# A change to a kernel

A Trainium2 kernel in Tile. Each change is traced through the code before it is run; then its result is given, and at the end why.

## The inputs

The reference program's inputs, by name, type and shape:

~~~text
x: float32 [8, 128, 512]
itok_B_2_6: int32 [8]
itok_B_3_7: int32 [8]
itok_Bx16_0_63: int32 [8, 16]
itok_B_207_1644: int32 [8]
itok_B_0_7: int32 [8]
L0_cond_W_gate: float32 [1376, 512]
L0_cond_W_up: float32 [1376, 512]
L0_cond_W_down: float32 [512, 1376]
L0_cond_A_gate: float32 [1, 16, 16, 512]
L0_cond_B_gate: float32 [1, 16, 1376, 16]
L0_cond_A_up: float32 [1, 16, 16, 512]
L0_cond_B_up: float32 [1, 16, 1376, 16]
L0_cond_A_down: float32 [1, 16, 16, 1376]
L0_cond_B_down: float32 [1, 16, 512, 16]
L0_ffn_base_W: float32 [512, 512]
L0_ffn_router_W: float32 [8, 512]
L0_ffn_lora_A: float32 [8, 512, 16]
L0_ffn_lora_B: float32 [8, 16, 512]
L1_cond_A: float32 [8, 512, 16]
L1_cond_B: float32 [8, 16, 512]
L1_ffn_A: float32 [8, 16, 512]
L1_ffn_B: float32 [8, 512, 16]
L1_ffn_Wr: float32 [8, 512]
L1_ffn_br: float32 [8]
L2_cond_Wq: float32 [4096, 512]
L2_cond_Wk: float32 [1024, 512]
L2_cond_Wv: float32 [1024, 512]
L2_cond_Wo: float32 [512, 4096]
L2_cond_q_norm_w: float32 [128]
L2_cond_k_norm_w: float32 [128]
L2_cond_k_cache: float32 [64, 32, 8, 128]
L2_cond_v_cache: float32 [64, 32, 8, 128]
L2_ffn_W: float32 [512, 512]
L2_ffn_b: float32 [512]
L2_ffn_A: float32 [512, 32]
L2_ffn_Bmat: float32 [32, 512]
L2_ffn_LiMEs: float32 [8, 32]
L3_cond_W: float32 [512, 512]
L3_cond_Wr: float32 [8, 512]
L3_cond_A: float32 [8, 16, 512]
L3_cond_B: float32 [8, 512, 16]
L3_ffn_A_w: float32 [512, 512]
L3_ffn_B_w: float32 [512, 512]
L3_ffn_Wq_w: float32 [16, 512]
L3_ffn_keys: float32 [64, 16]
~~~

## The kernel

This version passes the check below. Parts that the changes do not touch are left out, as marked.

~~~python
import itertools
import math
from contextlib import ExitStack
from types import SimpleNamespace
import concourse.bass as bass
import concourse.tile as tile
from concourse import bass_isa, mybir
from concourse._compat import with_exitstack
F32 = mybir.dt.float32
I32 = mybir.dt.int32
AF = mybir.ActivationFunctionType
ALU = mybir.AluOpType
AX = mybir.AxisListType
PSUM = bass.MemoryType.PSUM
P = 128
NB = 8
NT = NB * P
D = 512
# ... lines 19 to 22 left out
HQ, HK, HD = 32, 8, 128
L = 512
LK = L + P
NQ = 8
GK = HK // NQ
REP = HQ // HK
# ... lines 29 to 40 left out
def forward(ctx: ExitStack, tc: tile.TileContext, a: dict, out: bass.AP):
    nc = tc.nc
    pe, act, dve, pool, sp = nc.tensor, nc.scalar, nc.vector, nc.gpsimd, nc.sync
    def mm(o, lhsT, rhs, start, stop):
        pe.matmul(o, lhsT, rhs, start=start, stop=stop)
    const = ctx.enter_context(tc.tile_pool(name="const", bufs=1))
# ... lines 47 to 55 left out
        nc.dram_tensor(n, shape, F32, kind="Internal").ap()
        for n, shape in (("w3_turned", (D, D)), ("wB3_turned", (D, P)), ("A2_turned", (32, D)))
# ... lines 58 to 68 left out
        nc.dram_tensor(n, (rows_, P), F32, kind="Internal").ap() for n, rows_ in (("AdT", FF), ("wb1T", D))
    )
    c0 = ExitStack()
    w0 = c0.enter_context(tc.tile_pool(name="w0", bufs=1))
    cg = ExitStack()
    st = cg.enter_context(tc.tile_pool(name="st", bufs=2))
    def gate_weights(f, by=sp, parts=(slice(0, DC),)):
        fw = min(P, FF - f * P)
        fs = slice(f * P, f * P + fw)
# ... lines 78 to 83 left out
    for c in range(DC):
        for t in (slice(0, 256), slice(256, 512)) if c == 0 else (slice(0, 512),):
            sp.dma_start(x[:, c, t], a["xT"][c * P : (c + 1) * P, t])
        if c == 0:
            first = gate_weights(0, act, (slice(0, 1), slice(1, 2), slice(2, DC)))
# ... lines 89 to 108 left out
    def of_partition(name, l, scalar, op, r=None):
        t = const.tile([P, 1], F32, tag=name, name=name)
        if r is None:
# ... lines 112 to 119 left out
    ident = const.tile([P, P], F32, tag="ident", name="ident")
# ... lines 121 to 142 left out
    dve.tensor_scalar(ident, ramp, part, None, ALU.is_equal)
# ... lines 144 to 160 left out
    kvrow = {
        what: const.tile([P, NQ, NB * 4], I32, tag="kvrow_" + what, name="kvrow_" + what) for what in "vk"
    }
    def tables():
# ... lines 165 to 174 left out
        for what, order in (("v", "p (b c j) -> p b c j"), ("k", "p (b j c) -> p b c j")):
            selp = w0.tile([P, NB, 4, 4], F32, tag="selp", name="selp_" + what)
# ... lines 177 to 182 left out
            page = const.tile([P, NB * 4], F32, tag="page", name="page_" + what)
            yield dve.tensor_reduce(page.rearrange("p (b c) -> p b c", c=4), selp, AX.X, ALU.add)
            yield dve.tensor_scalar(page, page, 32.0, p_mod32, ALU.mult, ALU.add)
            for qd in range(NQ):
                yield dve.tensor_scalar(kvrow[what][:, qd, :], page, float(NQ), float(qd), ALU.mult, ALU.add)
    def load_small(dst_pool, name, shape, src, tag=None, bufs=None):
        kw = {} if bufs is None else {"bufs": bufs}
        t = dst_pool.tile(shape, F32, tag=tag or name, name=name, **kw)
        sp.dma_start(t, src)
# ... lines 192 to 195 left out
    def experts(tag, wmr, topk, mult, bias, wB, base, yT, evac, mid_of=None, width=136):
        M, E, T = {}, {}, {}
# ... lines 198 to 202 left out
        def mids(g, bank):
            m = sm.tile([P, HB, width], F32, tag="mid", name=f"mid_{tag}_{g}")
            for j in range(HB // 2):
                ps = bank([P, 2, width], f"midp_{tag}_{g}_{j}")
                for i in range(2):
                    t0 = (g * HB + 2 * j + i) * P
                    ops = operands(slice(t0, t0 + P))
                    for k, (l, r) in enumerate(ops):
                        mm(ps[:, i, :], l, r, k == 0, k == len(ops) - 1)
                act.copy(m[:, 2 * j : 2 * j + 2, :], ps)
            M[g] = m
        def route(g):
            n8 = [P, HB, 8]
            lg = M[g][:, :, 128:136]
            if bias is not None:
# ... lines 218 to 252 left out
        def mix(g, bank):
            pt = bank([P, HB, P], f"midTp_{tag}_{g}")
            for i in range(HB):
                pe.transpose(pt[:, i, :], E[g][:, i, :], ident)
            T[g] = sm.tile([P, 512], F32, tag="midT", name=f"midT_{tag}_{g}")
            act.copy(T[g], pt.rearrange("p i t -> p (i t)"))
        def outs(g, os, bank):
            tok = slice(g * 512, (g + 1) * 512)
            for o in os:
                ps = bank([P, 512], f"eo_{tag}_{g}_{o}")
                if base is not None:
                    for c in range(DC):
                        mm(ps, base[:, c, o * P : (o + 1) * P], yT[:, c, tok], c == 0, False)
                mm(ps, wB[:, o * P : (o + 1) * P], T[g], base is None, True)
# ... lines 267 to 283 left out
    with c0:
# ... lines 285 to 293 left out
        for _ in range(5):
# ... lines 295 to 298 left out
        def turned_by_parts(h):
            spare = h[:, NF - 2 : NF, :].rearrange("p f t -> p (f t)")
            half = 672
            for cols in (slice(0, half), slice(half, FF)):
# ... lines 303 to 317 left out
        def loaded(src, n, name, tag):
            k = n // P
            r = w0.tile([P, (n + P - 1) // P, P], F32, tag=tag, name=name)
            kept(sp.dma_start(r[:, 0:k, :], src[0 : k * P].rearrange("(f p) r -> p f r", p=P)))
            if n % P:
                kept(sp.dma_start(r[: n - k * P, k, :], src[k * P : n]))
            return r
        def transposed(t, n, name, tag=None):
            k = (n + P - 1) // P
            r = w0.tile([P, k, P], F32, tag=tag or name, name=name)
            for q in range(0, k, 4):
# ... lines 329 to 331 left out
                for i in range(m):
                    w = min(P, n - (q + i) * P)
                    pe.transpose(ps[:w, i, :], t[:, (q + i) * P : (q + i) * P + w], ident)
                act.copy(r[:, q : q + len(full), :], ps[:, 0 : len(full), :])
                if len(full) < m:
                    w = n - (q + m - 1) * P
                    act.copy(r[:w, q + m - 1, :], ps[:w, m - 1, :])
            return r
        def quarter(j):
            return slice(j * NT // 4, (j + 1) * NT // 4)
        def slot(j):
            return slice(j * 32, (j + 1) * 32)
# ... lines 344 to 400 left out
        def gates_by_seven(f, A, meanwhile):
            fw = min(P, FF - f * P)
            fs = slice(f * P, f * P + fw)
# ... lines 404 to 410 left out
            for g in range(TG):
# ... lines 412 to 416 left out
                kept(act.copy(p1, one[:, 0]))
# ... lines 418 to 431 left out
            for (W, t), at in (((Bg, tgm), ((0, 0), (1, 1))), ((Bu, tum), ((2, 0), (1, 0)))):
                for g in range(TG):
                    for i, (k, h_) in enumerate(at):
                        j = 2 * g + i
                        mmq(B[g][k][:, h_], W[slot(j), fs], t[slot(j), :], False, True)
            for g, (one, two, six, p1, u, _, _, _) in enumerate(B):
# ... lines 438 to 445 left out
        def lora_gates(f, banks):
            fw = min(P, FF - f * P)
            fs = slice(f * P, f * P + fw)
            for k, (B, t) in enumerate(((Bg, tgm), (Bu, tum))):
# ... lines 450 to 458 left out
        def down_loaded():
            for k in range(2):
                os_ = slice(2 * k * P, (2 * k + 2) * P)
# ... lines 462 to 469 left out
        def last_loaded():
            wl.append([wd[k][:, NF - 1, :] for k in range(2)])
            both = w0.tile([P, 2, D], F32, tag="Bu", name="wl_12")
            ends = [w0.tile([P, 2 * P], F32, tag=t, name=f"wl_3_{t}") for t in ("tgm", "tum")]
            wl.extend([[both[:, i, 2 * k * P : (2 * k + 2) * P] for k in range(2)] for i in range(2)])
            wl.append(ends)
            for t, h_ in ((both[:, 0], slice(0, D)), (both[:, 1], slice(0, D)), (ends[0], slice(0, 2 * P)), (ends[1], slice(2 * P, D))):
                kept(sp.dma_start(t[:LAST], a["WdT"][(NF - 1) * P : FF, h_]))
            for q, t, h_ in ((1, both[:, 0], slice(0, D)), (2, both[:, 1], slice(0, D)), (3, ends[0], slice(0, 2 * P)), (3, ends[1], slice(2 * P, D))):
# ... lines 479 to 500 left out
        kept = tc.keep_in_program_order
# ... lines 502 to 526 left out
        def weights_turned():
            for n in range(0, len(late_weights), 2):
                ts = []
                for i, (src, _) in enumerate(late_weights[n : n + 2]):
                    t = w0.tile([P, 2, D], F32, tag=("Ad", "Bg")[i], name=f"late_{n + i}")
                    m = math.prod(src.shape[1:])
                    first = t[:, 0, :m]
                    kept(sp.dma_start(first if len(src.shape) == 2 else first.rearrange("p (c j) -> p c j", j=src.shape[2]), src))
# ... lines 535 to 540 left out
        def ranks_to_ranks(wb1T):
# ... lines 542 to 544 left out
            act.copy(w11, ps)
        tdm = w0.tile([P, NT // 4], F32, tag="tdm", name="tdm")
        def lora_down(AdT):
# ... lines 548 to 553 left out
            for j in range(4):
                act.copy(h[LAST:, NF - 1, quarter(j)], tdm[slot(j), :])
        class Down:
# ... lines 557 to 567 left out
            def begin(self):
                a11, b11 = AW[self.k][0], HB_[self.g][0]
                self.into(self.even[:, 0], a11, b11, True)
                kept(act.copy(self.p1, self.even[:, 0]))
# ... lines 572 to 587 left out
            def out(self):
                for (i, j), ps in self.c.items():
                    y = y0[:, 2 * self.k + i, quarter(2 * self.g + j)]
                    if (i, j) == (0, 0):
                        act.copy(y, ps)
# ... lines 593 to 610 left out
        h_sums(1, st.tile([P, 3, NH, NT // 4], F32, tag="hs", name="hs_1", bufs=1), HB_.append)
# ... lines 612 to 628 left out
    psa = ExitStack()
    with psa:
        c2 = psa.enter_context(ExitStack())
        ps_ = psa.enter_context(tc.tile_pool(name="psa", bufs=2, space=PSUM, reuse_waits="tile"))
# ... lines 633 to 637 left out
        att = attention(tc, a, x, ident, lens, kvrow, part, ww, wop, ypool, sums, rot, eps, ps_, c2, chunks, mm)
# ... lines 639 to 642 left out
        def adapt(g):
            tok = slice(g * 512, (g + 1) * 512)
# ... lines 645 to 671 left out
        kept = nc.dram_tensor("kept_x", (P, DC, NT), F32, kind="Internal").ap()
# ... lines 673 to 679 left out
        def end_of(in_order):
            return ending(
                tc, a, out, x, ident, bias3, experts, late,
# ... lines 683 to 685 left out
        y2, end = att.run(late, end_of, bank, lambda: sp.dma_start(kept, x))
# ... lines 687 to 691 left out
        end.layer2(y2, bank, do=range(NB - 2, NB))
# ... lines 693 to 710 left out
    with tc.If(redo > 0):
        sp.dma_start(x, kept)
        y2 = attention_any(tc, a, x, ident, lens, kvrow, part, ww, wop, ypool, eps, rows, chunks, mm)
        with ExitStack() as c3:
# ... lines 715 to 720 left out
            end = ending(
                tc, a, out, x, ident, bias3, experts, late,
# ... lines 723 to 733 left out
def attention(tc, a, x, ident, lens, kvrow, part, ww, wop, ypool, sums, rot, eps, psa, c2, chunks, mm):
    nc = tc.nc
    pe, act, dve, pool, sp = nc.tensor, nc.scalar, nc.vector, nc.gpsimd, nc.sync
# ... lines 737 to 752 left out
    for m in ("k", "q"):
        ws = ap.tile([P, NB, HD], F32, tag="ts" + m, name="ts" + m)
        wx = ap.tile([P, NB, HD], F32, tag="tx" + m, name="tx" + m)
        for dst, w, tr in ((ws, straight[m], "cos"), (wx, crossed[m], "sin")):
            for i in range(2):
                h = slice(i * 64, (i + 1) * 64)
# ... lines 759 to 767 left out
    kvp = c2.enter_context(tc.tile_pool(name="kvp", bufs=2))
    wk = c2.enter_context(tc.tile_pool(name="wk", bufs=2))
# ... lines 770 to 772 left out
    S = {n: {} for n in range(len(steps))}
    turned, turned_new = (
        nc.dram_tensor("turned_" + name, (len(steps), 4, 32, 4, m, 32), F32, kind="Internal").ap()
# ... lines 776 to 779 left out
    def kept(i):
        return tc.keep_in_program_order(i) if running or i.ins.engine == pool.engine else i
    def pair(n):
        p = steps[n][1]
        return slice(2 * p, 2 * p + 2)
# ... lines 785 to 795 left out
    KW = HD + HW
# ... lines 797 to 809 left out
        for _ in ops:
            pass
    def gather(n, what):
        qd, p = steps[n]
        t = []
        for j in range(2):
            if what == "k":
                d = kvp.tile([P, 4, HD], F32, tag="kn", name=f"kn_{n}_{j}")
            else:
                d = vals[n % 2 * 2 + j]
            for c in range(4):
                i = (2 * p + j) * 4 + c
                kept(pool.indirect_dma_start(
                    out=d[:, c, :], out_offset=None, in_=kc if what == "k" else vc,
                    in_offset=bass.IndirectOffsetOnAxis(ap=kvrow[what][:, qd, i : i + 1], axis=0),
                ))
            t.append(d)
        S[n][what + "c"] = t
# ... lines 828 to 851 left out
            S[n]["A"], ops = combine(
                wk.tile([P, 4, 2, P], F32, tag=tag, name=f"xs_{n}", **({"bufs": 1} if tag == "xs" else {})), *parts
            )
        return ops
    def seven(A, B, name, u, two, out2, out4, c11, c12, c21, c22, at):
        a11, a12, a22, s1, s2, s3, s4 = A
        b11, b21, b22, t1, t2, t3, t4 = B
        n = u.shape[2]
        def now(where):
            if where in at:
                at[where]()
        def into(o, l, r, start):
            for c in range(2):
                kept(pe.matmul(
                    o, l[:, c, :], r[:, c, :], start=start and c == 0, stop=c == 1, skip_group_check=True
                ))
        one = psa.tile([P, n], F32, tag="mm", name=f"{name}_one", bufs=3)
        p6, p5, fresh = two()
        six = psa.tile([P, n], F32, tag="mm", name=f"{name}_six", bufs=3)
        into(one, a11, b11, True)
        kept(act.copy(u[:, 0], one))
        now("one")
        into(p6, s2, t2, True)
        now("six")
        into(p5, s1, t1, fresh)
        kept(dve.tensor_tensor(u[:, 1], p6, u[:, 0], ALU.add))
        now("u1")
        kept(dve.tensor_tensor(u[:, 2], p5, u[:, 1], ALU.add))
        now("u2")
        into(six, s3, t3, True)
        c22(six, u[:, 2])
        now("c22")
        into(one, a12, b21, False)
        c11(one)
        now("c11")
        into(p5, s4, b22, False)
        c12(p5, u[:, 1])
        now("c12")
        into(six, a22, t4, False)
        c21(six, u[:, 1])
        out2(u[:, 1])
        out4(u[:, 2])
    def nothing(_):
        pass
    def project(n, at={}):
        q = wk.tile([P, 2, REP, HD], F32, tag="q", name=f"q_{n}", bufs=1)
        k = wk.tile([P, 2, 1, HD], F32, tag="k", name=f"k_{n}", bufs=1)
        def places(j, i):
            heads = q[:, j, 2 * i : 2 * i + 2, :].rearrange("p h d -> p (h d)")
            if i:
                return (heads, slice(0, HW)), (vals[n % 2 * 2 + j][:, 4, :], slice(HW, KW))
            return (heads, slice(HD, KW)), (k[:, j, 0, :], slice(0, HD))
        def put(j, i):
            def f(ps, u):
                for to, here in places(j, i):
                    kept(dve.tensor_tensor(to, ps[:, here], u[:, here], ALU.add))
            return f
        def copied(ps):
            for to, here in places(0, 0):
                kept(act.copy(to, ps[:, here]))
        S[n].update(q=q, k=k, ssq=wk.tile([P, 2, REP + 1], F32, tag="ssq", name=f"ssq_{n}"))
        def two():
            p6 = psa.tile([P, KW], F32, tag="st", name=f"q_six_{n}", bufs=3)
            return p6, psa.tile([P, KW], F32, tag="mm", name=f"q_five_{n}", bufs=3), True
        seven(
            S[n]["A"], W[steps[n][0]].B, f"q_{n}",
            wk.tile([P, 3, KW], F32, tag="u", name=f"uq_{n}", bufs=1), two, nothing, nothing,
            copied, put(0, 1), put(1, 0), put(1, 1), at,
        )
    def squares(n, m, j, heads):
        for i in heads:
            sq = wk.tile([P, HD], F32, tag="sq", name=f"sq{m}_{n}_{j}_{i}", bufs=1)
            col = i if m == "q" else REP
            kept(act.activation(sq, S[n][m][:, j, i, :], AF.Square, accum_out=S[n]["ssq"][:, j, col : col + 1]))
    def squared(n):
        s = S[n]
        sq = wk.tile([P, 2 * REP + 2, HD], F32, tag="kt", name=f"sq_{n}", bufs=1)
        for v, here, to in (
            (s["q"][:, 1], slice(0, REP), s["ssq"][:, 1, 0:REP]), (s["k"][:, :, 0], slice(REP, REP + 2), s["ssq"][:, :, REP])
        ):
# ... lines 932 to 943 stand in the diff
                    to = u[:, b, :, lo : lo + 64]
                    kept(pool.tensor_tensor(
                        to, t[:, b, :, hi : hi + 64],
                        wx[:, b, lo : lo + 64].unsqueeze(2).to_broadcast(list(to.shape)), ALU.mult,
                    ))
            def straight_terms():
                kept(dve.tensor_tensor(r, t, ws.unsqueeze(2).to_broadcast(full), ALU.mult))
            S[n]["r" + m] = r, u
            return straight_terms
        S[n]["both"] = both
        terms("q", S[n]["q"], REP)()
        return terms("k", S[n]["k"], 1)
    def rotated(n):
        for m in "qk":
            r, u = S[n]["r" + m]
            kept(dve.tensor_tensor(r, r, u, ALU.add))
    def roots(n):
        s = S[n]
        s["rs"] = rs = wk.tile([P, 2, REP + 1], F32, tag="rs", name=f"rs_{n}")
        if n < 2:
            kept(pool.tensor_scalar(rs, s["ssq"], 1.0 / HD, EPS_RMS, ALU.mult, ALU.add))
            kept(pool.tensor_tensor(rs, rs, half, ALU.pow))
        else:
            kept(act.activation(rs, s["ssq"], AF.Sqrt, bias=eps, scale=1.0 / HD))
    def normed(n):
        s = S[n]
        r, rs = s["rq"][0], s["rs"]
        if n > 1:
            kept(dve.reciprocal(rs, rs))
        kept(dve.tensor_tensor(r, r, rs[:, :, 0:REP].unsqueeze(3).to_broadcast([P, 2, REP, HD]), ALU.mult))
    def turn_cached(n):
        s = S[n]
        t = wk.tile([P, 4, 8, 32], F32, tag="kt", name=f"kt_{n}", bufs=1)
        for j in range(2):
            kept(dve.transpose(
                t[:, :, 4 * j : 4 * j + 4, :], s["kc"][j].rearrange("p c (b d) -> p b c d", b=4)
            ))
        s["kT"] = wk.tile([P, 4, 8, 32], F32, tag="kT", name=f"kT_{n}")
        written(turned[n], t)
        return lambda: kept(sp.dma_start(s["kT"], turned[n].rearrange("b i a m d -> (b i) a m d")))
    def written(dst, t, by=(sp,)):
        for q in range(4):
# ... lines 986 to 1019 stand in the diff
        s["pT", j] = pT = wk.tile([P, NC, REP, P], F32, tag="pT", name=f"pT_{n}_{j}")
# ... lines 1021 to 1028 stand in the diff
                **(
                    dict(bias=hide[:, b, c : c + 1]) if c < 4
                    else dict(bias=0.0, scale=s["rs"][:, j, REP : REP + 1])
                ),
            ))
            for f in then.get(c, ()):
                f()
    def added(n, j):
        t, u = (wk.tile([P, REP * P], F32, tag=f"part{k}{j * (k == 0)}", name=f"part{k}_{n}_{j}", bufs=1) for k in range(2))
        c = [S[n]["pT", j][:, k, :, :].rearrange("p i t -> p (i t)") for k in range(NC)]
        S[n]["part", j] = t
        for o, l, r in ((t, c[0], c[1]), (u, c[2], c[3]), (t, t, u), (t, t, c[4])):
            kept(dve.tensor_tensor(o, l, r, ALU.add))
            yield
    def summed(n, j):
        s = S[n]
        if j == 0:
            s["rows"] = wk.tile([P, 4, 2, REP * 4], F32, tag="rows", name=f"rows_{n}", bufs=1)
        t = wk.tile([P, REP * 4, 32], F32, tag="part10", name=f"partT_{n}_{j}", bufs=1)
        kept(dve.transpose(t, s["part", j].rearrange("p (b d) -> p b d", d=32)))
        kept(dve.tensor_reduce(s["rows"][:, 0, j, :], t, AX.X, ALU.add))
    def inverted(n, meanwhile):
        rows = S[n]["rows"].rearrange("p g j b -> p g (j b)")
        for g in range(1, 4):
            kept(act.copy(rows[0:32, g, :], rows[32 * g : 32 * g + 32, 0, :]))
        meanwhile()
        r = wk.tile([32, 2, 32], F32, tag="inv", name=f"inv_{n}", bufs=1)
        kept(dve.tensor_reduce(r[:, 0, :], rows[0:32].rearrange("p g c -> p c g"), AX.X, ALU.add))
        kept(dve.reciprocal(r[:, 0, :], r[:, 0, :]))
        kept(dve.transpose(r[:, 1, :], r[:, 0, :]))
        S[n]["R"] = R = wk.tile([P, 2, REP, P], F32, tag="R", name=f"R_{n}", bufs=1)
        here = sums[2 * n : 2 * n + 2, :].rearrange("j c -> (j c)")
        kept(sp.dma_start(here.rearrange("(c a) -> c a", a=32), r[:, 1, :]))
        kept(sp.dma_start(R.rearrange("p j i t -> p (j i t)"), here.partition_broadcast(P)))
    def mix(n, j):
        v, pT = vals[n % 2 * 2 + j], S[n]["pT", j]
        S[n]["av", j] = ps = psa.tile([P, REP * P], F32, tag="av", name=f"av_{n}_{j}")
        for c in range(NC):
            kept(pe.matmul(
                ps, v[:, c, :], pT[:, c, :, :].rearrange("p i t -> p (i t)"), start=c == 0, stop=c == NC - 1,
                skip_group_check=True,
            ))
            yield
    def divided(n):
        S[n]["oT"] = late[0].tile([P, 2, REP, P], F32, tag="oT", name=f"oT_{n}")
        for j in range(2):
            oT, R = (t[:, j].rearrange("p i t -> p (i t)") for t in (S[n]["oT"], S[n]["R"]))
            kept(dve.tensor_tensor(oT, S[n]["av", j], R, ALU.mult))
    def outputs(n):
        oT = S[n]["oT"]
        S[n]["oA"], ops = combine(
            late[0].tile([P, 4, 2, P], F32, tag="os", name=f"os_{n}"),
            *(oT[:, j, 2 * h : 2 * h + 2, :] for j in range(2) for h in range(2)),
        )
        return ops
    def leave(n, at={}):
        qd, p = steps[n]
        A = S[n]["oA"]
        y2 = Y[0]
        def y(j, i):
            return y2[:, 2 * p + j, i * HW : (i + 1) * HW]
        def put(j, i):
            return lambda ps, u=None: kept(dve.tensor_tensor(y(j, i), ps, y(j, i), ALU.add))
        by = dve if n + 1 == len(steps) else pool
        def to_last(u):
            kept(by.tensor_tensor(y(1, 1), u, y(1, 1), ALU.add))
        def to_middle(u):
            t = y2[:, 2 * p : 2 * p + 2, :].rearrange("p j d -> p (j d)")[:, HW : 3 * HW]
            t = t.rearrange("p (k d) -> p k d", k=2)
            kept(by.tensor_tensor(t, t, u.unsqueeze(1).to_broadcast([P, 2, HW]), ALU.add))
        def two():
            t = psa.tile([P, 2, HW], F32, tag="mm", name=f"wo_two_{n}", bufs=3)
            return t[:, 0], t[:, 1], False
        seven(
            A, WO[qd].B, f"wo_{n}", wk.tile([P, 3, HW], F32, tag="u", name=f"uo_{n}", bufs=1), two, to_middle, to_last,
            put(0, 0), put(0, 1), put(1, 0), put(1, 1), at,
        )
    Y = []
    def scratch(shape, name):
        return wk.tile(shape, F32, tag="pT", name=name)
# ... lines 1109 to 1145 left out
    def run(pool_, end_of, bank, keep):
# ... lines 1147 to 1156 left out
        end, prepared = None, iter(())
# ... lines 1158 to 1160 left out
        for n, (qd, p) in enumerate(steps):
# ... lines 1162 to 1243 left out
def rotary(tc, rp, tp, lens, part, rows, kept):
# ... lines 1245 to 1247 left out
    norms = {n: rows(n + "_norm", HD, tp) for n in "qk"}
    shape = [P, NB, 64]
    pos = rp.tile([P, NB], F32, tag="pos", name="pos")
    trig = {n: rp.tile(shape, F32, tag=n, name=n) for n in ("sin", "cos")}
    straight, crossed = (
        {n: rp.tile([P, HD], F32, tag=f"{t}_{n}", name=f"{t}_{n}") for n in "qk"} for t in ("ws", "wx")
# ... lines 1254 to 1282 left out
def attention_any(tc, a, x, ident, lens, kvrow, part, ww, wop, ypool, eps, rows, chunks, mm):
    nc = tc.nc
    pe, act, dve, pool, sp = nc.tensor, nc.scalar, nc.vector, nc.gpsimd, nc.sync
    y2 = ypool.tile([P, NB, D], F32, tag="y", name="y2a")
    with ExitStack() as c2:
        rp = c2.enter_context(tc.tile_pool(name="rp", bufs=1))
        psa = c2.enter_context(tc.tile_pool(name="psa", bufs=2, space=PSUM))
        with tc.tile_pool(name="ra", bufs=1) as tp:
# ... lines 1291 to 1295 left out
        with tc.tile_pool(name="kpos_i", bufs=1) as tp:
# ... lines 1297 to 1300 left out
        kvp = c2.enter_context(tc.tile_pool(name="kvp", bufs=2))
        wk = c2.enter_context(tc.tile_pool(name="wk", bufs=2))
# ... lines 1303 to 1305 left out
        def rope(src, n, nh, tabs, tag):
            s4 = src.rearrange("p (h d) -> p h d", d=HD)
# ... lines 1308 to 1341 left out
        def gather(qd, b):
            kn = kvp.tile([P, 4, GK * HD], F32, tag="kn", name=f"kn_{qd}_{b}", bufs=1)
            vn = kvp.tile([P, 4, GK * HD], F32, tag="vn", name=f"vn_{qd}_{b}")
            for c in range(4):
                off = bass.IndirectOffsetOnAxis(ap=kvrow[:, qd, b * 4 + c : b * 4 + c + 1], axis=0)
                pool.indirect_dma_start(out=kn[:, c, :], out_offset=None, in_=kc, in_offset=off)
# ... lines 1348 to 1350 left out
            return kn, vn
        def project(qd, b):
            wkv, wq = W[qd]
            kn, vn = gather(qd, b)
            tok = slice(b * P, (b + 1) * P)
# ... lines 1356 to 1376 left out
            ps = psa.tile([P, 512], F32, tag="mm", name=f"kv_{id_}")
# ... lines 1378 to 1380 left out
            act.copy(kv, ps[:, 0 : 2 * nk])
            squares(kv[:, 0:nk], GK, GQ, f"k_{id_}")
            qs = []
            for g in range(GK):
                ps = psa.tile([P, 512], F32, tag="mm", name=f"q_{id_}_{g}")
# ... lines 1386 to 1388 left out
                act.copy(t, ps)
# ... lines 1390 to 1404 left out
            qs = [rope(t, "q", REP, tabs["q"], f"q_{id_}_{g}") for g, t in enumerate(qs)]
            return dict(id=id_, qs=qs, k=k2, kn=kn, vn=vn, kv=kv, mask=mask, nrs=nrs)
        def turn(s):
            id_ = s["id"]
            kT = wk.tile([P, GK, LK], F32, tag="kT", name=f"kT_{id_}")
            ps = psa.tile([P, GK, P], F32, tag="mm", name=f"kTn_{id_}")
            for g in range(GK):
                pe.transpose(ps[:, g, :], s["k"][:, g, :], ident)
            dve.tensor_copy(kT[:, :, L:LK], ps)
            qT = []
            for g in range(GK):
                ps = psa.tile([P, 512], F32, tag="mm", name=f"kTc_{id_}_{g}")
                for c in range(4):
                    pe.transpose(ps[:, c * P : (c + 1) * P], s["kn"][:, c, g * HD : (g + 1) * HD], ident)
                dve.tensor_copy(kT[:, g, 0:L], ps)
                ps = psa.tile([P, 512], F32, tag="mm", name=f"qTp_{id_}_{g}")
                for i in range(REP):
                    pe.transpose(ps[:, i * P : (i + 1) * P], s["qs"][g][:, i, :], ident)
                t = wk.tile([P, REP * P], F32, tag="qT", name=f"qT_{id_}_{g}", bufs=4)
                act.copy(t, ps)
                qT.append(t)
            s.update(qT=qT, kT=kT)
        def scores(s, g, i, id_):
            sc = psa.tile([P, LK], F32, tag="sc", name=f"sc_{id_}", bufs=3)
            lhsT = s["qT"][g][:, i * P : (i + 1) * P]
            mm(sc[:, 0:L], lhsT, s["kT"][:, g, 0:L], True, True)
            mm(sc[:, L:LK], lhsT, s["kT"][:, g, L:LK], True, True)
            return sc
        def softmax(s, g, i, sc, pT, id_):
# ... lines 1434 to 1443 left out
            for c in range(LK // P):
                pe.transpose(sc[:, c * P : (c + 1) * P], neg[:, c * P : (c + 1) * P], ident)
            src = sc.rearrange("p (c t) -> p c t", t=P)
            if i % 2:
                act.copy(pT[:, :, i, :], src)
            else:
                dve.tensor_copy(pT[:, :, i, :], src)
        def mix(s, qd, b, g, pT, id_):
            ps = psa.tile([P, 512], F32, tag="mm", name=f"av_{id_}")
# ... lines 1453 to 1457 left out
            act.copy(oT, ps)
            ps = psa.tile([P, 512], F32, tag="mm", name=f"wo_{id_}")
# ... lines 1460 to 1483 left out
        for n, (qd, b) in enumerate(steps):
# ... lines 1485 to 1502 left out
def ending(
    tc, a, out, x, ident, bias3, experts, early, tile_of_w2, tile_of_aw, room, chunks, mm, late_turned, kept=lambda i: i
):
    nc = tc.nc
    pe, act, dve, pool, sp = nc.tensor, nc.scalar, nc.vector, nc.gpsimd, nc.sync
# ... lines 1508 to 1511 left out
    def half(g):
        return slice(g * 512, (g + 1) * 512)
    def slot(j):
        return slice(j * 32, (j + 1) * 32)
    def mmq(o, lhsT, rhs, start, stop):
        return pe.matmul(o, lhsT, rhs, start=start, stop=stop, skip_group_check=True)
    def small(name, shape, src):
        t = early.tile(shape, F32, tag=name, name=name)
        kept(sp.dma_start(t, src))
# ... lines 1521 to 1535 left out
    def prepare(bank, room):
        A2T = room([32, D], "A2T")
        kept(sp.dma_start(A2T, late_turned[2]))
        for _ in range(3):
            yield
        ps = bank("mm", [P, DC, 8], "alp")
        for c in range(DC):
            kept(pe.matmul(ps[:, c, :], A2T[:, c * P : (c + 1) * P], LiT, start=True, stop=True))
        kept(act.copy(WH[:, :, 8:16], ps))
# ... lines 1545 to 1551 left out
    def turn(y2, b, bank):
        if not Y2T:
            Y2T.append(early.tile([P, DC, NT], F32, tag="yT", name="y2T"))
        ps = bank("mm", [P, DC, P], f"y2T_{b}")
        for c in range(DC):
            pe.transpose(ps[:, c, :], y2[:, b, c * P : (c + 1) * P], ident)
        (act.copy if b % 2 else dve.tensor_copy)(Y2T[0][:, :, b * P : (b + 1) * P], ps)
    def quarter(q):
        return slice(q * NT // 4, (q + 1) * NT // 4)
    def low(bank):
        ps = bank("mm", [P, NT // 4], "z2")
# ... lines 1563 to 1565 left out
        act.copy(zq, ps)
    def anchors(bank, meanwhile):
        ps = bank("mm", [P, P], "hdT")
# ... lines 1569 to 1574 left out
        ps = bank("mm", [P, NA, 32], "hd")
        pe.transpose(ps.rearrange("p q e -> p (q e)"), hdT, ident)
# ... lines 1577 to 1593 left out
    def routing():
        n8 = [P, NA, 8]
        def new(name, shape=n8):
            return sm.tile(shape, F32, tag="r_" + name, name=name + "2")
# ... lines 1598 to 1635 left out
    def gains(bank):
        p = Z["p"]
        pt = bank("mm", [P, NA, P], "pT2")
        for i in range(NA):
            pe.transpose(pt[:8, i, :], p[:, i, :], ident)
        pT = L3.w3.tile([8, NA * P], F32, tag="pT", name="pTs2")
        act.copy(pT, pt[:8].rearrange("p i t -> p (i t)"))
# ... lines 1643 to 1656 left out
    def delta(tags, bank):
        zp, Bm = Z["zp"], L3.Bm
        for i, tag in enumerate(tags):
# ... lines 1660 to 1669 left out
    def open3(w3, ex_sm):
        def load(name, shape, src):
            t = w3.tile(shape, F32, tag=name, name=name)
            sp.dma_start(t, src)
# ... lines 1674 to 1692 left out
    def copied(shape, name, ps, dst=None):
        t = L3.w3.tile(shape, F32, tag=name, name=name) if dst is None else dst
        act.copy(t, ps)
        return t
    def fold_scores(bank):
        ps = bank("mm", [P, D], "qwp")
# ... lines 1699 to 1701 left out
        ps = bank("mm", [P, P], "qbp")
# ... lines 1703 to 1706 left out
        ps = bank("mm", [P, DC, NE], "fkp")
# ... lines 1708 to 1710 left out
        ps = bank("mm", [P, NE], "gkp")
# ... lines 1712 to 1730 left out
    class Seven:
# ... lines 1732 to 1742 left out
        def begin(self):
            self.into(self.even[:, 0], self.A[0], self.B[0], True)
            act.copy(self.p1, self.even[:, 0])
# ... lines 1746 to 1758 left out
    S = {}
# ... lines 1760 to 1765 left out
    def fold_ranks(bank):
        L3.F = L3.w3.tile([P, DC, D], F32, tag="F3", name="F3")
        tw = room("o7", [P, 2, 4, 2, P], "W3s")
        for k in range(2):
# ... lines 1770 to 1772 left out
            for (i, j), (ps, more) in f.c.items():
                t = L3.F[:, 2 * k + i, j * 256 : (j + 1) * 256]
                if more is None:
                    act.copy(t, ps)
# ... lines 1777 to 1780 left out
        ps = bank("mm", [P, D], "gp")
# ... lines 1782 to 1786 left out
        M, T = L3.steps[4:]
        w3 = L3.w3
        n64 = [P, HB, NE]
        ps = bank("mm", n64, f"sc3_{g}")
        for i in range(HB):
            mm(ps[:, i, :], T[g][:, i * P : (i + 1) * P], L3.GK, True, True)
        def new(name, shape=n64):
# ... lines 1794 to 1818 left out
    def ranks(g, bank):
        T = L3.steps[5]
        NG = NE // 2
        for k in range(HB // 2):
# ... lines 1823 to 1825 left out
            for i in range(2):
                b = 2 * k + i
                zg = L3.w3.tile([P, 512], F32, tag="zg", name=f"zg_{g}_{b}", bufs=4)
                for j in range(2):
                    ps, more = f.c[i, j]
                    part = slice(j * 256, (j + 1) * 256)
                    mmq(ps, T[g][:, b * P : (b + 1) * P], L3.G[:, part], False, True)
                    if more is not None:
# ... lines 1834 to 1842 left out
    def turned(g, bank):
        for i in range(HB):
            b = g * HB + i
            ps = bank("mm", [P, DC, P], f"zT3_{b}")
            for c in range(DC):
                pe.transpose(ps[:, c, :], G3[b][:, c * P : (c + 1) * P], ident)
            act.copy(L3.zgT[:, :, b * P : (b + 1) * P], ps)
# ... lines 1850 to 1854 left out
    def last(g, k):
        f = S["o", g, k]
        f.go_on()
        for (i, j), (ps, more) in reversed(f.c.items()):
            o = 2 * k + i
            tok = slice(g * 512 + j * 256, g * 512 + (j + 1) * 256)
            t = x[:, o, tok]
            if more is not None:
                dve.tensor_tensor(t, t, more, ALU.add)
        for ij in ((1, 1), (0, 1), (0, 0), (1, 0)):
            ps = f.c[ij][0]
            o = 2 * k + ij[0]
            tok = slice(g * 512 + ij[1] * 256, g * 512 + (ij[1] + 1) * 256)
# ... lines 1868 to 1988 left out
~~~

## The check

Each version is built for the chip and then run in the instruction-level simulator with its race detector on. The run must end, and the outputs must be finite and agree with the reference within bounds. A version can fail by a data race, a semaphore race, a deadlock, NaN or inf, wrong values, a read of memory that it has not written, or a refusal by the build. The simulator fills memory that was never written with NaN and refuses most reads of bytes that still belong to an earlier tile. Tile gives a tile its slot at its first write; tiles of one tag take their slots in the order in which the code first writes them, while other ready work may be reordered; a deadlock over slots is found when the kernel is built.

## Change 1, to the kernel above

~~~diff
--- before.py
+++ after.py
@@ -932,12 +932,12 @@
             kept(dve.tensor_tensor(sq[:, here], v, v, ALU.mult))
             kept(dve.tensor_reduce(to, sq[:, here], AX.X, ALU.add))
     def rotate(n):
-        both = wk.tile([P, 2 * REP + 2, HD], F32, tag="r", name=f"r_{n}", bufs=1)
-        views = {"q": both[:, 0 : 2 * REP], "k": both[:, 2 * REP :]}
+        both = wk.tile([P, 2, REP + 1, HD], F32, tag="r", name=f"r_{n}", bufs=1)
+        views = {"q": both[:, :, 0:REP], "k": both[:, :, REP:]}
         def terms(m, t, nh):
             full = [P, 2, nh, HD]
             ws, wx = (w[:, pair(n), :] for w in tabs[m])
-            r = views[m].rearrange("p (j h) d -> p j h d", j=2)
+            r = views[m]
             u = wk.tile(full, F32, tag="v" + m, name=f"v{m}_{n}", bufs=1)
             for b in ((slice(0, 1), slice(1, 2)) if nh > 1 else (slice(0, 2),)):
                 for lo, hi in ((0, 64), (64, 0)):
@@ -986,34 +986,34 @@
             kept(by[q % len(by)].dma_start(dst[:, :, q].rearrange("b i m d -> i b m d"), t[32 * q : 32 * q + 32]))
     def turn(n, by=(sp,)):
         s = S[n]
-        m = 2 * REP
-        t = wk.tile([P, 4, m + 2, 32], F32, tag="kt", name=f"qkt_{n}", bufs=1)
-        done = kept(dve.transpose(t, s["both"].rearrange("p m (b d) -> p b m d", b=4)))
-        s["qT"] = wk.tile([P, 4, m, 32], F32, tag="qT", name=f"qT_{n}", bufs=1)
-        s["kn"] = wk.tile([P, 2, 4, 32], F32, tag="kTn", name=f"kTn_{n}", bufs=1)
+        m = REP + 1
+        t = wk.tile([P, 4, 2 * m, 32], F32, tag="kt", name=f"qkt_{n}", bufs=1)
+        done = kept(dve.transpose(t, s["both"].rearrange("p j m (b d) -> p b (j m) d", b=4)))
+        new_turned(n)
         written(turned_new[n], t, by)
         return done
+    def new_turned(n):
+        S[n]["qk"] = [
+            wk.tile([P, 4, REP + 1, 32], F32, tag=f"qk{j}", name=f"qk_{n}_{j}", bufs=1) for j in range(2)
+        ]
     def turn_at_once(n):
         s = S[n]
-        m = 2 * REP
-        s["qT"] = qT = wk.tile([P, 4, m, 32], F32, tag="qT", name=f"qT_{n}", bufs=1)
-        s["kn"] = kn = wk.tile([P, 2, 4, 32], F32, tag="kTn", name=f"kTn_{n}", bufs=1)
-        for h in (slice(0, REP), slice(REP, m), slice(m, m + 2)):
-            k = h.stop - h.start
-            ps = psa.tile([P, k, P], F32, name=f"turned_{n}_{h.start}", **(
+        new_turned(n)
+        for j, hs in ((0, range(REP)), (1, range(REP)), (None, None)):
+            k = 2 if j is None else REP
+            ps = psa.tile([P, k, P], F32, name=f"turned_{n}_{j}", **(
                 dict(tag="av") if n == 0 and k == REP else dict(tag="st", bufs=3)
             ))
             for i in range(k):
-                kept(pe.transpose(ps[:, i, :], s["both"][:, h.start + i, :], ident))
-            to = qT[:, :, h, :].rearrange("p a m t -> p m a t") if k == REP else kn
-            kept(act.copy(to, ps.rearrange("p m (a t) -> p m a t", t=32)))
+                kept(pe.transpose(ps[:, i, :], s["both"][:, i, REP, :] if j is None else s["both"][:, j, i, :], ident))
+            for to, i in ((s["qk"][j][:, :, 0:REP], slice(0, REP)),) if j is not None else (
+                (s["qk"][i][:, :, REP:], slice(i, i + 1)) for i in range(2)
+            ):
+                kept(act.copy(to.rearrange("p a m t -> p m a t"), ps[:, i].rearrange("p m (a t) -> p m a t", t=32)))
     def fetch(n):
-        s = S[n]
-        m = 2 * REP
         src = turned_new[n].rearrange("b i a m d -> (b i) a m d")
-        kept(sp.dma_start(s["qT"], src[:, :, 0:m, :]))
-        for j in range(2):
-            kept(sp.dma_start(s["kn"][:, j], src[:, :, m + j, :]))
+        for j, t in enumerate(S[n]["qk"]):
+            kept(sp.dma_start(t, src[:, :, j * (REP + 1) : (j + 1) * (REP + 1), :]))
     def weigh(n, j, then={}):
         s = S[n]
         b = 2 * steps[n][1] + j
@@ -1021,8 +1021,8 @@
         for c in range(NC):
             ps = psa.tile([P, REP * P], F32, tag="st", name=f"st_{n}_{j}_{c}", bufs=3)
             kept(pe.matmul(
-                ps, s["kT"][:, c, 4 * j : 4 * j + 4, :] if c < 4 else s["kn"][:, j],
-                s["qT"][:, :, REP * j : REP * (j + 1), :].rearrange("p a i t -> p i a t"), start=True, stop=True,
+                ps, s["kT"][:, c, 4 * j : 4 * j + 4, :] if c < 4 else s["qk"][j][:, :, REP, :],
+                s["qk"][j][:, :, 0:REP, :].rearrange("p a i t -> p i a t"), start=True, stop=True,
             ))
             kept(act.activation(
                 pT[:, c, :, :].rearrange("p i t -> p (i t)"), ps, AF.Exp,
~~~

### Trace

1. The diff, in order.
   - `rotate`: tag "r" changes from [P, 10, HD] to [P, 2, 5, HD], and the "q" and "k" views become strided slices.
   - `turn`: the transpose source is flattened from (j m). `qT` and `kn` are dropped and `new_turned(n)` is called.
   - `new_turned`: makes two tiles [P, 4, 5, 32] under tags "qk0" and "qk1", each bufs=1.
   - `turn_at_once`: three PSUM groups, with the copies going into `qk`.
   - `fetch`: two DMAs instead of three.
   - `weigh`: at c = 4 both matmul operands come from `s["qk"][j]`.

2. Shapes in `rotate`. With REP = 4, `both` holds 1280 fp32, 5120 bytes per partition, as before.
   - `both[:, :, 0:REP]` is [P, 2, 4, 128] with steps 640, 128, 1. `both[:, :, REP:]` is [P, 2, 1, 128] starting at element 512.
   - `full = [P, 2, nh, HD]` matches both: nh = 4 for q, nh = 1 for k.
   - `dve.tensor_tensor(r, t, ws.unsqueeze(2).to_broadcast(full), ALU.mult)` has three free dimensions per operand, as the earlier split by (j h) had.
   - `normed` multiplies `s["rq"][0]` by rs broadcast to [P, 2, REP, HD], the same shape. `rotated` adds u of `full` shape.
   The dtype is fp32 in SBUF, so the engine rules are unchanged.

3. Do the q and k views cover each other's elements? For j = 0, q holds elements 0..511 and k 512..639. For j = 1, q holds 640..1151 and k 1152..1279. The two are disjoint and together cover all 1280. Every element is written by a `straight_terms` on VectorE: q's is called inside `rotate`, while k's is returned to a caller in unprinted lines, as before. If the dependency tracker took the strided views as wide ranges, it could only add order within one VectorE queue that is already in program order through `kept`.

4. The transpose in `turn`. `s["both"].rearrange("p j m (b d) -> p b (j m) d", b=4)`: j steps 640 and m steps 128 with count 5, and 5 * 128 = 640, so (j m) merges into one dimension of step 128 and count 10. The source is [P, 4, 10, 32], and t is [P, 4, 2 * m, 32] = [P, 4, 10, 32]. The access pattern equals the old one; only the meaning of index 0..9 moves: 0..3 are q heads of j = 0, 4 is k of j = 0, 5..8 are q of j = 1, 9 is k of j = 1.

5. The DRAM side. `written(turned_new[n], t, by)` writes `dst[:, :, q]` for q = 0..3 from `t[32 * q : 32 * q + 32]`, which is [32, 4, 10, 32]. The old t also had `m + 2` = 10, so the shape of `turned_new`, whose m is in lines left out, still fits. `fetch` reads `src[:, :, j * (REP + 1) : (j + 1) * (REP + 1), :]`, so j = 0 takes 0:5 and j = 1 takes 5:10. Each is [128, 4, 5, 32] into [P, 4, 5, 32]. Local index 4 is the k row of that j. The DRAM read after the write still goes through `turned_new[n]`, inside the ranges written, so the tracked dependency remains. The Trainium skill (DMA: Bandwidth & Descriptors) says that one queue does not order a dependent DMA and a completion wait is needed. Tile derives that wait from the overlapping DRAM access, and neither read has left the tracked tensor.

6. `turn_at_once`, first group: j = 0, k = 4, ps [P, 4, P], 2048 bytes, one bank. Transposes i = 0..3 read `both[:, 0, i, :]`. The conditional yields one pair, `(s["qk"][0][:, :, 0:REP], slice(0, REP))`. The destination is rearranged to [P, 4, 4, 32] in m, a, t. `ps[:, i]` with i = slice(0, 4) is [P, 4, 128], rearranged to [P, 4, 4, 32]. The shapes agree, with three free dimensions on each side. j = 1 does the same with `both[:, 1, i, :]`.

7. Last group: j = None, k = 2, ps [P, 2, P]. Transposes read `both[:, i, REP, :]` for i = 0, 1, the k rows of j = 0 and j = 1. Does `s["qk"][None]` get evaluated? No: the conditional expression takes the else arm. Does the generator's i clash with the loop's i? A generator expression has its own scope, so i runs 0, 1. Trip 0 gives `qk[0][:, :, 4:]` from `ps[:, 0:1]`, trip 1 gives `qk[1][:, :, 4:]` from `ps[:, 1:2]`. Each is [P, 1, 4, 32] on both sides. `hs` is unused and harmless.

8. PSUM tags. At n = 0 the groups with k = 4 use "av" and the last uses "st" with bufs=3, and at other n all use "st". Old slices of length 4, 4, 2 made the same choices in the same order. The names `turned_n_0`, `turned_n_1`, `turned_n_None` differ from each other. The last tile now has two ScalarE readers instead of one; both are traced accesses, so its slot is released after both. No bank gets a new unordered pair.

9. Are all bytes of each `qk` tile written before `weigh`? On the `turn_at_once` path 0:REP comes from the first two groups and index 4 from the last: 5 of 5 rows for every a. On the `turn` path `fetch` fills the whole tile. `weigh` reads `s["qk"][j][:, :, REP, :]`, [P, 4, 32] with steps 160 and 1, equal to the old `kn[:, j]` in (a, t) order. The moving operand `p a i t -> p i a t` is [P, 4, 4, 32] with steps 32, 160, 1: 512 columns, i outer, matching the `pT` view "p i t". The q heads are those of block j.

10. Is the strided stationary operand legal? It starts at element 128 of the tile, 4-byte aligned, with the partition from dim 0 and two free dimensions giving 128 columns. The Trainium skill (SBUF — State Buffer) describes an operand as a start address with step/count pairs in a 4-D layout. The pattern fits, and its end, 3 * 160 + 128 + 31 = 639, lies inside the 640 elements of the tile.

11. Slots with bufs=1. First writes go qk0 then qk1 for each n, matching creation. Could `fetch(n)` now wait on something behind it? The old `qT` of step n-1 was read by `weigh(n-1, 0)` and `weigh(n-1, 1)`, so its successor waited for both. Now qk0 waits only for j = 0 and qk1 for j = 1. The old first DMA waited at least as long, so no new cycle appears in the printed order; the order in `run` is left out.

12. Space: old 4096 + 1024 = 5120 bytes; new 2 * 4 * 5 * 32 * 4 = 5120 bytes. 2560 is 20 * 128, so a rounding to 128 bytes adds nothing. Tags "qT" and "kTn" vanish from the printed attention code; a use in the unprinted part of `run` cannot be judged. The "qT" in `attention_any` belongs to a different pool with its own names.

13. Weighing. No fault was met. The riskiest new access is the k row `s["qk"][j][:, :, REP, :]` together with the interleaved DRAM layout. It closes through the merge 5 * 128 = 640 and the slice `j * (REP + 1) : (j + 1) * (REP + 1)`. What remains is an unseen reader of the removed keys, or a builder limit on the strided weights. The forecast is that the version passes.

Verdict before the run: it passes the check (chance of passing: 88 in 100).

### Result

The version was refused by the build.

~~~text
AssertionError: matmul: the stationary operand (lhsT) lowers to [[640, 128], [160, 4], [1, 32]], which must be a [K, M] pattern with exactly one free dimension (got 3 dims including the partition dim); slice or rearrange lhsT so its free dims merge (the compiler back end: "RHS AP can only have one free dimension")
  line 1986, in kernel: forward(tc, a, out)
  line 686, in forward: y2, end = att.run(late, end_of, bank, lambda: sp.dma_start(kept, x))
  line 1163, in run: weigh(n, 0)
  line 1023, in weigh: kept(pe.matmul(
~~~

## Trying a fix

The message refuses the stationary operand of the matmul in `weigh(n, 0)`. It lowers to `[[640, 128], [160, 4], [1, 32]]`: 128 partitions with a row of 640 elements, then four runs of 32 elements at step 160. Step 160 is (REP + 1) * 32, since `new_turned` shapes each tile `[P, 4, REP + 1, 32]` and `weigh` takes `s["qk"][j][:, :, REP, :]` at c = 4. Runs of 32 at step 160 do not merge, while the old `kn[:, j]` had step 32 and merged to 128. Step 10 of the trace counted two free dimensions and accepted them; lhsT allows one. The repair stores each j's key as 128 adjacent elements. Placing it behind that j's queries in the same tile keeps both tags and their size. `fetch` then needs separate query and key copies, because the DRAM rows interleave them; every copy keeps the dimensions of an earlier one.

~~~diff
--- before.py
+++ after.py
@@ -994,6 +994,8 @@
         return done
     def new_turned(n):
+        ts = [wk.tile([P, 5, REP * 32], F32, tag=f"qk{j}", name=f"qk_{n}_{j}", bufs=1) for j in range(2)]
         S[n]["qk"] = [
-            wk.tile([P, 4, REP + 1, 32], F32, tag=f"qk{j}", name=f"qk_{n}_{j}", bufs=1) for j in range(2)
+            (t[:, 0:4, :].rearrange("p a (m t) -> p a m t", t=32), t[:, 4, :].rearrange("p (a t) -> p a t", t=32))
+            for t in ts
         ]
     def turn_at_once(n):
@@ -1007,12 +1009,14 @@
             for i in range(k):
                 kept(pe.transpose(ps[:, i, :], s["both"][:, i, REP, :] if j is None else s["both"][:, j, i, :], ident))
-            for to, i in ((s["qk"][j][:, :, 0:REP], slice(0, REP)),) if j is not None else (
-                (s["qk"][i][:, :, REP:], slice(i, i + 1)) for i in range(2)
+            for to, i in ((s["qk"][j][0], slice(0, REP)),) if j is not None else (
+                (s["qk"][i][1].unsqueeze(2), slice(i, i + 1)) for i in range(2)
             ):
                 kept(act.copy(to.rearrange("p a m t -> p m a t"), ps[:, i].rearrange("p m (a t) -> p m a t", t=32)))
     def fetch(n):
         src = turned_new[n].rearrange("b i a m d -> (b i) a m d")
-        for j, t in enumerate(S[n]["qk"]):
-            kept(sp.dma_start(t, src[:, :, j * (REP + 1) : (j + 1) * (REP + 1), :]))
+        for j, (q, k) in enumerate(S[n]["qk"]):
+            m = j * (REP + 1)
+            kept(sp.dma_start(q, src[:, :, m : m + REP, :]))
+            kept(sp.dma_start(k, src[:, :, m + REP, :]))
     def weigh(n, j, then={}):
         s = S[n]
@@ -1022,6 +1026,6 @@
             ps = psa.tile([P, REP * P], F32, tag="st", name=f"st_{n}_{j}_{c}", bufs=3)
             kept(pe.matmul(
-                ps, s["kT"][:, c, 4 * j : 4 * j + 4, :] if c < 4 else s["qk"][j][:, :, REP, :],
-                s["qk"][j][:, :, 0:REP, :].rearrange("p a i t -> p i a t"), start=True, stop=True,
+                ps, s["kT"][:, c, 4 * j : 4 * j + 4, :] if c < 4 else s["qk"][j][1],
+                s["qk"][j][0].rearrange("p a i t -> p i a t"), start=True, stop=True,
             ))
             kept(act.activation(
~~~

The key view now has steps 32 and 1 over counts 4 and 32, which merge into one free dimension of 128, as the old `kn[:, j]` did. Each tile still holds 640 fp32, 2560 bytes, and the 512 query and 128 key elements cover it. `fetch` issues four copies, one more than originally, each with an earlier copy's dimension count. The remaining risks are the unsqueezed key view in the copies and a scheduling fault in left-out code that the refusal hid. Chance of passing: 87 in 100.

The patched version passed the check.

The run confirms that the build accepts the merged key operand and that the patched version passes the check; it was not run on a chip. The patch cures the fault for the check. It keeps one tile per j but gives up the two-copy `fetch`: there are now four. The cause's "`fetch` then needs separate query and key copies" is too strong. It holds for the query layout that the patch chose, with a outside the head index. With the queries stored head by head and the key as the fifth run of 128, one copy per j and a could describe the move; that was not tried. `t[:, 4, :]` fits the key only because `REP` is 4.

## Why change 1 failed

The rule that decides the case comes from the builder: the free dimensions of the `lhsT` of a plain matmul (one without `perf_mode=DoubleRow`) have to merge into one. Two dimensions of more than one element merge only where the outer step equals the inner step times the inner count. Before the change the key had a tile of its own, so `s["kn"][:, j]` was one run. The moving operand has several free dimensions, and the patched version passes with it.

On a chip. The build refuses this version, so no program exists and nothing reaches a chip.

The trace in hindsight. Step 10 visited the right operand and called it legal. It assumed that the general 4-D layout on the Trainium skill's SBUF page is all that an operand has to meet. The narrower limit for `lhsT` comes from the message.

Step 9 had already read off "steps 160 and 1" and compared the operand with the old `kn[:, j]` only in (a, t) order. That order is equal, but the old tile [P, 2, 4, 32] had steps 32 and 1 and merged. The printed code gave a hint: the stationary views `s["kT"][:, c, 4 * j : 4 * j + 4, :]`, `s["kn"][:, j]` and `l[:, c, :]` each have one free dimension after merging, while `.rearrange("p a i t -> p i a t")` stands on the moving side.

Step 13 named the key row as the riskiest access and closed it by the index sums of the layout, which do not ask whether the row merges. It then named "a builder limit on the strided weights" as a remaining risk, but did not follow it up. The end of the pattern in step 10 and the byte sums in step 12 are right.

To carry over. When a change alters the tile layout or the slice behind the stationary operand of a plain matmul (one without `perf_mode=DoubleRow`), work out the lowered steps of the `lhsT` slice and check that its free dimensions merge into one; a moving operand with several free dimensions does not show that `lhsT` may have them.
